# A change to a kernel

A Trainium2 kernel in raw Bass for eight cores. Each change is traced through the code before it is run; then its result is given, and at the end why.

## The inputs

The reference program's inputs, by name, type and shape, before any split over the cores:

~~~text
L0_attn_x: float32 [4, 4096, 1024]
L0_attn_qW: float32 [4, 256, 256]
L0_attn_qb: float32 [4, 256]
L0_attn_kW: float32 [4, 256, 256]
L0_attn_kb: float32 [4, 256]
L0_attn_vW: float32 [4, 256, 256]
L0_attn_vb: float32 [4, 256]
L0_attn_oW: float32 [4, 256, 256]
L0_attn_ob: float32 [4, 256]
L0_attn_J: float32 [1024]
L0_ffn_weight: float32 [1024, 1024]
L0_ffn_bias: float32 [1024]
L1_attn_Wq: float32 [1024, 1024]
L1_attn_bq: float32 [1024]
L1_attn_Wk: float32 [1024, 128]
L1_attn_bk: float32 [128]
L1_attn_Wv: float32 [1024, 128]
L1_attn_bv: float32 [128]
L1_attn_Wo: float32 [1024, 1024]
L1_attn_bo: float32 [1024]
L1_ffn_W_r: float32 [1024, 1024]
L1_ffn_W_k: float32 [1024, 1024]
L1_ffn_W_v: float32 [1024, 1024]
L1_ffn_mu_r: float32 [1024]
L1_ffn_mu_k: float32 [1024]
~~~

## The kernel

This version passes the check below. Parts that the changes do not touch are left out, as marked.

~~~python
import numpy as np
import ml_dtypes
import contextlib
import concourse.bass as bass
import concourse.mybir as mybir
from concourse.bass_utils import run_bass_kernel_spmd
F32 = mybir.dt.float32
BF16 = mybir.dt.bfloat16
F32R = mybir.dt.float32r
I32 = mybir.dt.int32
AF = mybir.ActivationFunctionType
ALU = mybir.AluOpType
AX = mybir.AxisListType
MAGIC = float(np.float32(1.5 * 2 ** 23))
D = 1024
SEQ = 4096
SPAN = 2176
NSL = SPAN // 128
QUAT_TAB = {
    (0, 0): (0, 1), (0, 1): (1, -1), (0, 2): (2, -1), (0, 3): (3, -1),
    (1, 0): (1, 1), (1, 1): (0, 1), (1, 2): (3, -1), (1, 3): (2, 1),
    (2, 0): (2, 1), (2, 1): (3, 1), (2, 2): (0, 1), (2, 3): (1, -1),
    (3, 0): (3, 1), (3, 1): (2, -1), (3, 2): (1, 1), (3, 3): (0, 1),
# ... lines 24 to 36 stand in the diff
        out += [("k", i, 0), ("k", i, 1), ("v", i, 0), ("v", i, 1)]
        if i < NT:
            out += [("q", i, 0), ("q", i, 1)]
    return out
def pv_plan():
    plan, due, last = {}, [], 0
    for m, (T, c, s) in enumerate(STEPS):
        last = max(last, m + (4 if s == 0 and m else 2))
        due.append(last)
    for m, n in enumerate(due):
        plan.setdefault(n, []).append(m)
    return plan
def b_plan():
# ... lines 50 to 113 stand in the diff
PAIR_AT = {"s": 0.0, "mx": 0.4, "ex": 1.38, "tp": 2.22, "pt": 2.93}
HALF_AT = {"pv": (10.29, 10.12), "na": (11.35, 10.59), "o": (13.86, 14.07), "z3": (14.17, 14.65),
           "r": (20.53, 19.33), "sga": (20.92, 21.67), "k": (22.42, 22.64), "relu": (23.77, 23.78),
# ... lines 117 to 120 left out
ENGINE = {"pe": ("s", "tp", "pv", "at", "o", "xt", "r", "k", "v"),
          "dve": ("mx", "na", "z3", "st3", "n3", "u", "st4", "n4"),
          "act": ("ex", "ate", "r3", "xte", "sga", "sg1", "sg2", "relu", "r4"),
          "pool": ("resl", "res", "mix", "sq", "z4"), "sp": ("st",)}
# ... lines 125 to 139 left out
class Counts:
# ... lines 141 to 143 left out
    def handle(self, sem):
        if sem not in self.handles:
            self.handles[sem] = self.stack.enter_context(self.nc.semaphore("S_" + sem))
            self.n[sem] = 0
        return self.handles[sem]
    def up(self, sem, *key, by=1):
        h = self.handle(sem)
        self.n[sem] += by
        self.value[(sem,) + key] = self.n[sem]
        return h, by
    def at(self, sem, *key):
        if self.known and (sem,) + key not in self.known:
            raise KeyError((sem,) + key)
        return self.handle(sem), self.known.get((sem,) + key, 1)
def build_program(known):
    nc = bass.Bass("TRN2", target_bir_lowering=False)
    def din(name, shape, dt=F32):
        return nc.dram_tensor(name, shape, dt, kind="ExternalInput").ap()
# ... lines 162 to 179 left out
    FWD = nc.dram_tensor("FWD", [128, 8 * D], BF16, kind="Internal").ap()
    OBD = nc.dram_tensor("OBD", [1, D], F32, kind="Internal").ap()
    Y2SP = nc.dram_tensor("Y2SP", [SPAN, D], BF16, kind="Internal").ap()
    YOUT = nc.dram_tensor("YOUT", [SPAN, D], F32, kind="ExternalOutput").ap()
    stack = contextlib.ExitStack()
    with (
        nc.sbuf_tensor("TY2", [128, 18496], F32) as TY2t,
        nc.sbuf_tensor("TY3", [128, 18944], F32) as TY3t,
        nc.sbuf_tensor("TE", [128, 20480], BF16) as TEt,
        nc.sbuf_tensor("TX", [128, 5120], F32) as TXt,
        nc.sbuf_tensor("BIASB", [128, 64], F32) as BIASB_t,
        nc.sbuf_tensor("SMALL", [128, 192], F32) as SMALL_t,
# ... lines 192 to 195 left out
    ):
        C = Counts(nc, stack, known)
        up, at = C.up, C.at
        TY2 = TY2t.ap(); TY3 = TY3t.ap(); TE = TEt.ap(); TX = TXt.ap()
        BIASB = BIASB_t.ap(); SMALL = SMALL_t.ap(); PALL = PALL_t.ap(); IDB = IDB_t.ap()
        def bview(t, byte_off, cols):
            return t.bitcast(BF16)[:, byte_off // 2:byte_off // 2 + cols]
        def fview(t, byte_off, cols):
            return t.bitcast(F32)[:, byte_off // 4:byte_off // 4 + cols]
        def PB(b, a, n, dt=None):
            if dt is not None:
                return PALL.bitcast(dt)[:, 1024 * b + a: 1024 * b + a + n]
            return PALL[:, 512 * b + a: 512 * b + a + n]
        def KB(c, a, n, p0=0, np_=128):
# ... lines 210 to 216 stand in the diff
        def QTB(sgn, w, ih, half):
            a = (0 if sgn > 0 else 2048) + (w * 2 + ih) * 256 + half * 128
            return bview(TE, 32768, 4096)[:, a:a + 128]
        VWB = bview(TE, 0, 8 * D)
        VPOS = bview(TY2, 61440, 2048)
        OPOS = bview(TY2, 57344, 2048)
        def OSTG(comp):
            return bview(TY2, 40960 + comp * 4096, 2048)
        VBST = fview(TY2, 36864, 1024)
        OBST = fview(TY2, 32768, 1024)
        OBROW = fview(TY2, 28672, 1024)
        def XA(p, c, a, n):
            if p == 0:
                return bview(TE, 16384, 4096)[:, c * 512 + a:c * 512 + a + n]
# ... lines 231 to 235 left out
        def QS(h, j, n):
            return bview(TY2, 65792 + h * 4096, 2048)[:, j * 512:j * 512 + n]
        WB = bview(TE, 0, 8 * D)
        def EXPS(m):
            return bview(TE, 16384, RING * 1024)[:, (m % RING) * 1024:(m % RING + 1) * 1024]
        OBB = fview(TE, 28672, 1024)
        def QB(c, a, n, p0=0, np_=128):
            return TE[p0:p0 + np_, 16384 + c * 512 + a:16384 + c * 512 + a + n]
        def Z(j):
# ... lines 245 to 256 stand in the diff
        XLAST = bview(TY3, 20480, D)
# ... lines 258 to 264 stand in the diff
        def V1(kc, n=1):
# ... lines 266 to 273 stand in the diff
            return bview(TY2, 51200 + ((8 * t + p) % 9) * 1536, 768)
        def PX(t, p):
            return bview(TY3, 24576 + (p % 4) * 1536, 768)
# ... lines 277 to 284 left out
        XK, SG, KA, AT1 = (bview(TY2, 65792 + 2048 * k, D) for k in range(4))
# ... lines 286 to 290 left out
        def DEN(t, a, n):
            return SMALL[:, (t % 2) * 16 + a:(t % 2) * 16 + a + n]
        def NEGM(t, a, n):
            return SMALL[:, 32 + (t % 2) * 16 + a:32 + (t % 2) * 16 + a + n]
        UNITS = a_units()
        NU = len(UNITS)
# ... lines 297 to 306 stand in the diff
            if j:
                return (T, j - 1)
            return (T - 1, TILES[T - 1][1] // 128 - 1) if T else ("w", 7)
        @block.sync
        def _(y):
            y.dma_start(out=SMALL[:, 0:8], in_=JV).then_inc(*up("jload", by=16))
            y.dma_start(out=SMALL[:, 8:16], in_=KB4).then_inc(*up("kb4", by=16))
            y.dma_start(out=VBST, in_=VBI.broadcast_to([128, D])).then_inc(*up("vbst", by=16))
            y.dma_start(out=SMALL[:, 16:24], in_=QB4).then_inc(*up("qb4", by=16))
            y.dma_start(out=OBST, in_=OBI.broadcast_to([128, D])).then_inc(*up("obst", by=16))
            for comp in range(4):
                y.wait_ge(*at("ostg", comp))
# ... lines 319 to 325 stand in the diff
                                in_=bview(TY2, 65792 + h * 4096, 2048).rearrange("p (c w) -> p c w", w=512)[:, :, 0:w]
                                ).then_inc(*up("qst%d" % h, i, by=16))
            def q_load(T, c):
                a, w = TILES[T]
                y.dma_start(out=QB(c, 0, w), in_=QD[c, :, a:a + w]).then_inc(*up("ql%d" % c, T, by=16))
            y.wait_ge(*at("qst0", NT - 1))
            y.wait_ge(*at("qst1", NT - 1))
            for c in range(8):
                q_load(0, c)
            for dst, src_ap in ((BIASB[:, 32:40], B1Q), (BIASB[:, 40:41], B1K)):
                y.dma_start(out=dst, in_=src_ap).then_inc(*up("b1", by=16))
            y.wait_ge(*at("obd"))
            y.wait_ge(*at("aev", UIDX[("k", 7, 1)], 3))
            y.dma_start(out=OBB, in_=OBD.broadcast_to([128, D])).then_inc(*up("obb", by=16))
            y.wait_ge(*at("aev", NU - 1, 3))
            y.dma_start(out=FBB, in_=FB.broadcast_to([128, D])).then_inc(*up("fbb", by=16))
            def beside(it):
                for name, *k in BP["sp"].get(it, ()):
                    if name == "fw":
                        if k[0] >= 4:
                            y.wait_ge(*at("quant", "w", k[0] - 4))
                        y.dma_start(out=Z(k[0]), in_=FW[128 * k[0]:128 * k[0] + 128, :]
                                    ).then_inc(*up("zl%d" % (k[0] % 4), "w", k[0], by=16))
                    elif name == "fwst":
                        y.wait_ge(*at("tev", "w", 7))
                        y.dma_start(out=FWD, in_=WB).then_inc(*up("fwst", by=16))
                    elif name == "wld":
                        T, which = k
                        y.wait_ge(*at("fwst"))
# ... lines 355 to 368 stand in the diff
                        r0 = TILES[T][0] + 128 * j
                        y.dma_start(out=Z(j), in_=XST[r0:r0 + 128, :]).then_inc(*up("zl%d" % j, T, j, by=16))
                    elif name == "y2":
# ... lines 372 to 382 stand in the diff
                                              ).then_inc(*up("x2_%d" % i, by=16))
            for n in range(NST):
                beside(n)
                T, c, s = STEPS[n]
                if s == SPP[T] - 1 and T + 1 < NT:
                    y.wait_ge(*at("sc", n))
                    q_load(T + 1, c)
            for it in BP["sp"]:
                if it >= NST:
                    beside(it)
            y.wait_ge(*at("y2sp", *LASTB))
            y.dma_start(out=B1BB, in_=B1O.broadcast_to([128, D])).then_inc(*up("b1o", by=16))
            y.dma_start(out=BAND, in_=BANDM).then_inc(*up("band", by=16))
            y.dma_start(out=MU[:, 0:8], in_=MUR).then_inc(*up("mu", by=16))
            y.dma_start(out=MU[:, 8:16], in_=MUK).then_inc(*up("mu", by=16))
            for name, t in CP["sp"]:
                y.wait_ge(*at("n4", t))
                y.dma_start(out=YOUT[128 * t:128 * t + 128, :], in_=Z4(t)).then_inc(*up("yout%d" % (t % 2), t, by=16))
# ... lines 401 to 403 left out
        def _(g):
            def table(dst, W_ap, sem):
                g.dma_start(out=dst.rearrange("p (w h c) -> p w h c", h=2, c=256),
                            in_=W_ap.rearrange("w (h p) c -> p w h c", p=128)).then_inc(*up(sem, by=16))
            def x_load(i):
# ... lines 409 to 411 left out
                if i >= 2:
                    kind = ("q" if i - 2 < NT else "v", i - 2, 1)
                    g.wait_ge(*at("amm", UIDX[kind], 3))
                for c in range(0, 8, 4):
                    g.dma_start(out=dst[:, c:c + 4, :], in_=src[:, c:c + 4, :]).then_inc(*up("x%d" % (i % 2), i, by=16))
# ... lines 417 to 422 left out
            g.dma_start(out=IDB, in_=IDENT).then_inc(*up("idb", by=16))
# ... lines 424 to 437 left out
            def weight(dst, W_ap, sem):
                g.dma_start(out=dst.rearrange("p (c n) -> p c n", c=8), in_=W_ap.rearrange("(c p) n -> p c n", p=128)
                            ).then_inc(*up(sem, by=16))
            def beside(it):
                for name, *k in BP["pool"].get(it, ()):
                    if name == "xb":
# ... lines 444 to 446 left out
                        g.tensor_tensor(Z(j), Z(j), OBB, ALU.add).then_inc(*up("xb", T, j))
                    elif name == "xf":
                        T, j = k
                        g.wait_ge(*at("fbb"))
                        g.wait_ge(*at("quant", T, j))
                        g.tensor_tensor(Z(j), Z(j), FBB, ALU.add).then_inc(*up("xf", T, j))
                    elif name == "w1qkv":
                        g.wait_ge(*at("sc", BASE[4] + 2 * SPP[4] - 1))
                        weight(W1QB, W1Q, "w1q")
                        g.wait_ge(*at("sc", BASE[4] + 3 * SPP[4] - 1))
                        weight(W1KB, W1K, "w1k")
# ... lines 458 to 473 stand in the diff
                if name == "resl":
                    if t >= 2:
                        g.wait_ge(*at("n3", t - 2))
                    else:
                        g.wait_ge(*at("pre", 3, 9))
                    g.dma_start(out=Z3(t), in_=Y2SP[128 * t:128 * t + 128, :]).then_inc(*up("resl%d" % (t % 2), t, by=16))
                elif name == "res":
                    g.wait_ge(*at("b1o"))
                    g.wait_ge(*at("resl%d" % (t % 2), t))
                    g.tensor_tensor(Z3(t), Z3(t), B1BB, ALU.add).then_inc(*up("res", t))
                elif name == "mix":
                    new, old = X3T(t)[:, :, 1:129], X3T(t)[:, :, 0:128]
# ... lines 486 to 492 left out
                    g.tensor_tensor(d3, new, old, ALU.subtract).then_inc(*up("dif", t))
                    g.wait_ge(*at("dif", t))
                    g.wait_ge(*at("mu"))
                    for i, (dst, name_) in enumerate(((XR, "rmm"), (XK, "kmm"))):
# ... lines 497 to 504 left out
                        g.tensor_tensor(dst.rearrange("p (c x) -> p c x", x=128), m3, old, ALU.add
                                        ).then_inc(*up("mix", t, i))
                elif name == "sq":
# ... lines 508 to 513 left out
                    g.tensor_tensor(KA[:, 512 * nh:512 * nh + 512], rl, rl, ALU.mult).then_inc(*up("sq2", t, nh))
                else:
                    g.wait_ge(*at("u", t, 0))
                    g.wait_ge(*at("u", t, 1))
                    g.tensor_tensor(Z4(t), Z4(t), X3(t), ALU.add).then_inc(*up("z4", t))
        @block.scalar
        def _(s):
            s.wait_ge(*at("jred"))
            s.activation(SMALL[:, 32:40], SMALL[:, 24:32], AF.Sin, accum_out=SMALL[:, 40:41]).then_inc(*up("sin"))
# ... lines 523 to 529 stand in the diff
                    s.wait_ge(*at("amm", u, j))
                    if j == 0:
                        s.wait_ge(*at("bias"))
# ... lines 533 to 535 left out
                    s.activation(SQ(h, j, n), PB(4 * (u % 2) + j, 0, n), AF.Square,
                                 bias=BIASB[:, col + oc:col + oc + 1]).then_inc(*up("sq", u, j))
# ... lines 538 to 541 left out
            def rstd_b(name, T, j):
                base = 96 + 16 * j if name == "r1" else 160
                var = SMALL[:, base + 13:base + 14]
# ... lines 545 to 547 left out
                s.activation(var, var, AF.Exp, scale=-0.5).then_inc(*up(name, T, j))
            def beside(it):
                for name, T, j in BP["act"].get(it, ()):
# ... lines 551 to 564 stand in the diff
            s.wait_ge(*at("cv"))
            for m in range(NST):
# ... lines 567 to 573 stand in the diff
                if it >= NST:
                    beside(it)
            s.wait_ge(*at("y2sp", *LASTB))
            for name, t, *k in CP["act"]:
                if name == "ex":
                    p, = k
                    s.wait_ge(*at("mx", t, p))
                    for hh in (0, 1):
                        c = 2 * p + hh
                        if hh == 0 and 8 * t + p >= 4:
                            s.wait_ge(*at("tp", t if p > 3 else t - 1, (p - 4) % 8))
                        op = s.activation(PX(t, p)[:, hh * 384:hh * 384 + 384], PB(2 * (p % 2) + hh, 0, 384), AF.Exp,
                                          bias=NEGM(t, c, 1), scale=1.0, accum_out=DEN(t, 8 * hh + p, 1))
                    op.then_inc(*up("ex", t, p))
                elif name == "pt":
# ... lines 589 to 593 left out
                    s.activation(PT(t, p), PB(4 + tbank[("tp", t, p)], 0, 768, BF16), AF.Copy).then_inc(*up("pt1", t, p))
                elif name == "ate":
# ... lines 596 to 599 left out
                    s.activation(AT1, PB(4 + tbank[("at", t)], 0, D, BF16), AF.Copy).then_inc(*up("ate", t))
# ... lines 601 to 624 left out
                elif name == "relu":
# ... lines 626 to 629 left out
                    s.activation(RL[:, 512 * nh:512 * nh + 512], PB(6 + nh, 0, 512), AF.Relu).then_inc(*up("relu", t, nh))
# ... lines 631 to 638 left out
        def _(v):
            def chain(op):
                op.then_inc(*up("dv", C.n.get("dv", 0)))
                v.wait_ge(C.handle("dv"), C.n["dv"])
# ... lines 643 to 653 left out
            v.tensor_scalar(bview(TE, 28672, 2048), bview(TE, 24576, 2048), -1.0, None, ALU.mult).then_inc(*up("kneg"))
# ... lines 655 to 682 left out
            v.tensor_scalar(BIASB[:, 63:64], PB(4, 0, 1), 0.1 / 1024.0, None, ALU.mult).then_inc(*up("cv"))
# ... lines 684 to 694 left out
            v.tensor_scalar(bview(TE, 36864, 2048), bview(TE, 32768, 2048), -1.0, None, ALU.mult).then_inc(*up("qneg"))
            for u, (kind, i, h) in enumerate(UNITS):
                if kind == "v":
                    for j in range(4):
# ... lines 699 to 707 left out
                        v.tensor_tensor(VB(sub, a, 512), PB(4 * (u % 2) + j, 0, 512), VBB[:, a:a + 512], ALU.add
                                        ).then_inc(*up("aev", u, j))
                    if u == 3:
                        v.wait_ge(*at("opos"))
# ... lines 712 to 718 stand in the diff
                v.wait_ge(*at("sq", u, 3))
                v.tensor_tensor(SQ(h, 2, n), SQ(h, 2, n), SQ(h, 3, n), ALU.add).then_inc(*up("s23", u))
                v.wait_ge(*at("s01", u))
                v.wait_ge(*at("s23", u))
                v.tensor_tensor(SQ(h, 0, n), SQ(h, 0, n), SQ(h, 2, n), ALU.add).then_inc(*up("ssum", u))
                v.wait_ge(*at("rn", u))
                if kind == "q" and i:
                    v.wait_ge(*at("qst%d" % h, i - 1))
                for j in range(4):
                    oc = h + 2 * j
                    dst = KB(oc, 512 * i, n) if kind == "k" else QS(h, j, n)
                    v.scalar_tensor_tensor(dst, PB(4 * (u % 2) + j, 0, n), BIASB[:, col + oc:col + oc + 1], SQ(h, 0, n),
                                           ALU.add, ALU.mult).then_inc(*up("aev", u, j))
            def quant(T, j):
                z = Z(j)
                bmax, scl, rec = SMALL[:, 0:32], SMALL[:, 32:64], SMALL[:, 64:96]
                if T == "w":
                    v.wait_ge(*at("zl%d" % (j % 4), "w", j))
                else:
                    v.wait_ge(*at("n1", T, j))
# ... lines 739 to 757 left out
                op.then_inc(*up("quant", T, j))
                v.wait_ge(*at("quant", T, j))
            def add_stats(name, j, T, mm, base, base_ready):
                for nh in range(2):
# ... lines 762 to 764 left out
                    v.wait_ge(*at(mm, T, j, nh))
                    v.tensor_tensor(zh, PB(4 + nh, 0, 512), zh, ALU.add).then_inc(*up(name, T, j, nh))
                for nh in range(2):
                    v.wait_ge(*at(name, T, j, nh))
                    op = v.bn_stats(SMALL[:, base + 6 * nh:base + 6 * nh + 6], Z(j)[:, nh * 512:nh * 512 + 512])
                chain(op)
                v.bn_aggr(SMALL[:, base + 12:base + 14], SMALL[:, base:base + 12]
                          ).then_inc(*up("r1v" if name == "z1" else "r2v", T, j))
            def beside(it):
                for name, T, j in BP["dve"].get(it, ()):
                    if name == "quant":
                        quant(T, j)
                    elif name == "tev":
                        v.wait_ge(*at("tmm", T, j))
                        src = PB(4, 0, 1024, BF16)
                        if T == "w":
                            v.tensor_copy(WB.rearrange("p (c o) -> p c o", o=D)[:, :, j * 128:j * 128 + 128],
                                          src.rearrange("p (c o) -> p c o", o=128)).then_inc(*up("tev", T, j))
# ... lines 783 to 789 stand in the diff
                    elif name == "n1":
                        v.wait_ge(*at("r1", T, j))
                        v.tensor_scalar(Z(j), Z(j), SMALL[:, 108 + 16 * j:109 + 16 * j],
                                        SMALL[:, 109 + 16 * j:110 + 16 * j], ALU.subtract, ALU.mult
                                        ).then_inc(*up("n1", T, j))
# ... lines 795 to 802 stand in the diff
                            v.memset(V1(0), 0.0)
                            v.memset(V1(1 + NSL), 0.0).then_inc(*up("pads"))
                            v.wait_ge(*at("b1v"))
                        v.wait_ge(*at("pre", T, j))
                        v.tensor_tensor(V1(1 + 4 * T, w // 128).rearrange("p (c d) -> p c d", d=128),
                                        PB(pbank[(T, j)], 0, w).rearrange("p (c d) -> p c d", d=128),
                                        B1VB.unsqueeze(1).broadcast_to([128, w // 128, 128]), ALU.add
# ... lines 810 to 816 stand in the diff
                NM, DN = MQ[:, 0:w], TQ[:, 0:w]
# ... lines 818 to 830 stand in the diff
                for m in PV.get(n, ()):
                    T, c, s = STEPS[m]
                    if s == SPP[T] - 1:
                        att_out(T, c)
            for it in BP["dve"]:
                if it >= NST + 8:
                    beside(it)
            v.wait_ge(*at("y2sp", *LASTB))
            NA_FIRST = 0 if HALF_AT["na"][0] < HALF_AT["na"][1] else 1
            for name, t, *k in CP["dve"]:
# ... lines 841 to 847 left out
                elif name == "pt":
# ... lines 849 to 853 left out
                    v.tensor_copy(PT(t, p), PB(4 + tbank[("tp", t, p)], 0, 768, BF16)).then_inc(*up("pt0", t, p))
# ... lines 855 to 867 left out
                elif name == "z3":
# ... lines 869 to 872 left out
                    v.tensor_tensor(zh, PB(6 + nh, 0, 512), zh, ALU.add).then_inc(*up("z3", t, nh))
# ... lines 874 to 889 left out
                elif name == "n3":
# ... lines 891 to 893 left out
                    v.tensor_scalar(X3(t), Z3(t), SMALL[:, 140:141], SMALL[:, 141:142], ALU.subtract, ALU.mult
                                    ).then_inc(*up("n3", t))
                elif name == "u":
# ... lines 897 to 901 left out
                    v.tensor_tensor(Z4(t)[:, nh * 512:nh * 512 + 512], PB(6 + nh, 0, 512), SG[:, nh * 512:nh * 512 + 512],
                                    ALU.mult).then_inc(*up("u", t, nh))
                else:
                    v.wait_ge(*at("r4", t))
                    v.tensor_scalar(Z4(t), Z4(t), SMALL[:, 156:157], SMALL[:, 157:158], ALU.subtract, ALU.mult
                                    ).then_inc(*up("n4", t))
        @block.tensor
        def _(t):
            t.wait_ge(*at("sin"))
# ... lines 911 to 917 stand in the diff
                    t.wait_ge(*at("kneg"))
                elif u == 1:
                    t.wait_ge(*at("cv"))
                elif kind == "q" and i == 0:
# ... lines 922 to 924 left out
                for j in range(4):
                    if u >= 2:
                        t.wait_ge(*at("aev", u - 2, j))
                    dst = PB(4 * (u % 2) + j, 0, n)
                    for ic in range(8):
                        if kind == "v":
                            lhsT, rhs = XA(i % 2, ic, 128 * (2 * h + j // 2), 128), VWB[:, ic * D + 512 * (j % 2):
                                                                                      ic * D + 512 * (j % 2) + 512]
                        else:
                            w_idx, sgn = QUAT_TAB[(j, ic // 2)]
                            lhsT = (KTB if kind == "k" else QTB)(sgn, w_idx, ic % 2, h)
                            rhs = XA(i % 2, ic, 0, n)
                        op = t.matmul(dst, lhsT, rhs, start=(ic == 0), stop=(ic == 7))
                    op.then_inc(*up("amm", u, j))
            def scores(m):
                T, c, s = STEPS[m]
                w = TILES[T][1]
# ... lines 942 to 946 left out
                for x in range(k):
                    for hh in (0, 1):
                        op = t.matmul(PB(2 * (m % 2) + hh, x * w, w), KB(c, (s * k + x) * 128, 128, 64 * hh, 64),
                                      QB(c, 0, w, 64 * hh, 64), start=True, stop=True, tile_position=(64 * hh, 0))
                op.then_inc(*up("sc", m))
            def pv(m):
# ... lines 953 to 982 stand in the diff
                    bank[4 + nh] = (done, T, j, nh)
            def beside(it):
                for name, T, j, *part in BP["pe"].get(it, ()):
                    if name == "o":
# ... lines 987 to 993 stand in the diff
                        free(4)
                        for c in range(8):
                            op = t.transpose(PB(4, c * 128, 128, BF16), XD[:, c * 128:c * 128 + 128], IDB)
                        op.then_inc(*up("tmm", T, j))
                        bank[4] = ("tev", T, j)
# ... lines 999 to 1011 stand in the diff
                                    op = t.matmul(PB(pbank[(T, j)], 128 * x, 128), X2(T, ic, 128 * x, 128),
                                                  W1VB[:, 128 * ic:128 * ic + 128], start=(ic == 0), stop=(ic == 7))
                                else:
                                    lhsT = (W1KB[:, 128 * ic:128 * ic + 128] if j == 0 else
                                            W1QB[:, D * ic + 128 * (j - 2):D * ic + 128 * (j - 1)])
                                    op = t.matmul(PB(pbank[(T, j)], 0, w), lhsT, X2(T, ic, 0, w),
                                                  start=(ic == 0), stop=(ic == 7))
                        op.then_inc(*up("pre", T, j))
                    else:
# ... lines 1021 to 1027 stand in the diff
                    scores(n)
                if n == 1:
                    t.wait_ge(*at("aev", NU - 1, 3))
                for m in PV.get(n, ()):
                    pv(m)
                beside(n)
            for it in BP["pe"]:
                if it >= NST + 8:
                    beside(it)
# ... lines 1037 to 1044 stand in the diff
                free(6 + nh)
                for ic in range(8):
                    op = t.matmul(PB(6 + nh, 0, 512), lhs[:, 128 * ic:128 * ic + 128],
                                  weight[:, ic * D + nh * 512:ic * D + nh * 512 + 512], start=(ic == 0), stop=(ic == 7))
                op.then_inc(*up(name, t_, nh))
                bank[6 + nh] = done
            for name, t_, *k in CP["pe"]:
                if name == "s":
# ... lines 1053 to 1055 left out
                    for hh in (0, 1):
                        t.matmul(PB(2 * (p % 2) + hh, 0, 384), IDB, BAND, start=True, stop=False)
                    for hh in (0, 1):
                        op = t.matmul(PB(2 * (p % 2) + hh, 0, 384), Q1(p, 128 * t_, 128, 64 * hh, 64),
                                      K1(128 * t_, 384, 64 * hh, 64), start=False, stop=True, tile_position=(64 * hh, 0))
# ... lines 1061 to 1095 left out
                elif name == "o":
                    nh, = k
                    t.wait_ge(*at("ate", t_))
                    t.wait_ge(*at("w1o"))
                    square("omm1", t_, nh, AT1, W1OB, ("z3", t_, nh))
                elif name == "r":
                    nh, = k
                    t.wait_ge(*at("mix", t_, 0))
                    t.wait_ge(*at("wr"))
# ... lines 1105 to 1181 left out
~~~

## The check

Each version is built for the chip and then run in the instruction-level simulator with its race detector on. The run must end, and the outputs must be finite and agree with the reference within bounds. A version can fail by a data race, a semaphore race, a deadlock, NaN or inf, wrong values, a read of memory that it has not written, or a refusal by the build. The simulator fills memory that was never written with NaN and refuses most reads of bytes that still belong to an earlier tile.

## Change 1, to the kernel above

~~~diff
--- before.py
+++ after.py
@@ -24,13 +24,15 @@
 }
 BIAS_SGN = np.array([[1, -1, -1, -1], [1, 1, 1, -1], [1, -1, 1, 1], [1, 1, -1, 1]],
                     np.float32)
-TILES = [(0, 512), (512, 512), (1024, 512), (1536, 512), (2048, 128)]
+TILES = [(2048, 128), (0, 512), (512, 512), (1024, 512), (1536, 512)]
 NT = len(TILES)
 STEPS = [(T, c, s) for T, (a, w) in enumerate(TILES) for c in range(8) for s in range(32 * w // 512)]
 NST = len(STEPS)
 SPP = [32 * w // 512 for a, w in TILES]
 BASE = [sum(8 * SPP[t] for t in range(T)) for T in range(NT + 1)]
 RING = 6
+def q_tile(i):
+    return (i + 1) % NT
 def a_units():
     out = []
     for i in range(8):
@@ -50,64 +52,89 @@
     plan = {e: {} for e in ("pe", "dve", "act", "pool", "sp")}
     def put(e, it, *what):
         plan[e].setdefault(it, []).append(what)
-    def chunk(T, j, o, b, e1, e2):
+    def chunk(T, j, o, b, d):
         put("pool", o, "xb", T, j)
         for i in range(8):
-            put("pe", o + i, "o", T, j, i)
-        put("dve", o + 9, "z1", T, j)
-        put("act", o + min(14, e1 - 1), "r1", T, j)
-        put("dve", o + e1, "n1", T, j)
+            put("pe", o + d * i, "o", T, j, i)
+        z = o + 7 * d + 2
+        put("dve", z, "z1", T, j)
+        put("act", z + 2 + 2 * d, "r1", T, j)
+        put("dve", z + 3 + 3 * d, "n1", T, j)
         put("dve", b, "quant", T, j)
         put("pool", b + 8, "xf", T, j)
         put("pe", b + 10, "t", T, j)
         put("dve", b + 11, "tev", T, j)
         for i in range(8):
-            put("pe", b + 13 + i, "f", T, j, i)
-        put("dve", b + 22, "z2", T, j)
-        put("act", b + min(27, e2 - 1), "r2", T, j)
-        put("dve", b + e2, "n2", T, j)
-        put("sp", b + e2, "y2", T, j)
+            put("pe", b + 13 + d * i, "f", T, j, i)
+        z = b + 13 + 7 * d + 2
+        put("dve", z, "z2", T, j)
+        put("act", z + 3 + d, "r2", T, j)
+        put("dve", z + 2 + 3 * d, "n2", T, j)
+        put("sp", z + 2 + 3 * d, "y2", T, j)
     for k in range(8):
-        b = 8 + 16 * k
+        b = BASE[1] + 6 + 16 * k
         put("dve", b, "quant", "w", k)
         put("pe", b + 10, "t", "w", k)
         put("dve", b + 11, "tev", "w", k)
         put("sp", max(b - 60, 0), "fw", k)
-    put("sp", 140, "fwst")
-    put("sp", 150, "wld", 0, "o")
+    B = BASE[1] + 134
+    put("sp", B, "fwst")
+    put("sp", B + 2, "wld", 0, "o")
+    put("sp", B, "xld", 0, 0)
+    chunk(0, 0, B + 16, B + 42, 1)
+    put("sp", B + 25, "wld", 0, "f")
+    put("sp", B + 65, "wld", 1, "o")
     for j in range(4):
-        put("sp", 160, "xld", 0, j)
-    for T in range(1, NT):
+        put("sp", B + 71 if j == 0 else B, "xld", 1, j)
+    for T in range(2, NT):
         B = BASE[T]
-        if TILES[T][1] == 512:
-            for j, o in enumerate((10, 20, 36, 46)):
-                chunk(T - 1, j, B + o, B + 72 + 32 * j, 18, 33)
-            put("sp", B + 56, "wld", T - 1, "f")
-            put("sp", B + 192, "wld", T, "o")
-            for j in range(4):
-                put("sp", B + 106 + 32 * j, "xld", T, j)
-        else:
-            for j, o in enumerate((4, 12, 20, 28)):
-                chunk(T - 1, j, B + o, B + 34 + 20 * j, 14, 27)
-            put("sp", B + 37, "wld", T - 1, "f")
-            put("sp", B + 116, "wld", T, "o")
-            put("sp", B + 62, "xld", T, 0)
-    put("pool", BASE[NT - 1] + 17, "w1qkv")
-    put("pool", NST + 12, "w1o")
-    E = BASE[NT] + 58
-    put("pool", E + 41, "wr")
-    chunk(NT - 1, 0, E, E + 20, 14, 27)
-    put("sp", E + 9, "wld", NT - 1, "f")
-    for i in range(4):
-        put("sp", NST + 5 * i if i < 3 else E, "x2", i)
-        e = NST + 14 + 8 * i if i < 3 else E + 35
+        for j in range(4):
+            chunk(T - 1, j, B + 4 + 16 * j, B + 72 + 32 * j, 2)
+            put("sp", B + 110 + 32 * j, "xld", T, j)
+        put("sp", B + 67, "wld", T - 1, "f")
+        put("sp", B + 196, "wld", T, "o")
+    L = NT - 1
+    B = BASE[L]
+    put("pool", B + 66, "w1qkv")
+    put("sp", B + 220, "x2", 4)
+    for i in range(2):
+        put("sp", B + 230, "x2", i)
+    E = NST + 8
+    put("sp", E, "x2", 2)
+    put("sp", E + 2, "wld", L, "f")
+    put("pool", E + 30, "w1o")
+    put("pool", E + 90, "wr")
+    def prep(i, e, d):
         for oc in range(10):
-            put("pe", e + oc, "pre", i, oc)
-            put("dve" if oc == 1 else "act", e + oc, "prev", i, oc)
-    put("sp", E + 50, "x2", 4)
-    for oc in range(10):
-        put("pe", E + 60 + oc, "pre", 4, oc)
-        put("dve" if oc == 1 else "act", E + 60 + oc, "prev", 4, oc)
+            put("pe", e + d * oc, "pre", i, oc)
+            put("dve" if oc == 1 else "act", e + d * oc + 0.5, "prev", i, oc)
+    def last(j, o, n1, q, t, z2, n2):
+        put("pool", NST - 8 + 2 * j, "xb", L, j)
+        for i in range(8):
+            put("pe", o + 0.1 * i, "o", L, j, i)
+        put("dve", o + 2, "z1", L, j)
+        put("act", o + 2.6, "r1", L, j)
+        put("dve", n1, "n1", L, j)
+        put("dve", q, "quant", L, j)
+        put("pool", q + 8, "xf", L, j)
+        put("pe", q + 8.6, "t", L, j)
+        put("dve", t, "tev", L, j)
+        for i in range(8):
+            put("pe", t + 0.6 + 0.1 * i, "f", L, j, i)
+        put("dve", z2, "z2", L, j)
+        put("act", z2 + 3, "r2", L, j)
+        put("dve", n2, "n2", L, j)
+        put("sp", n2, "y2", L, j)
+    last(0, E + 0, E + 10, E + 12, E + 25, E + 36.2, E + 51)
+    last(1, E + 5, E + 25.2, E + 27, E + 38.5, E + 52.5, E + 65.2)
+    last(2, E + 18, E + 37.5, E + 42, E + 53, E + 65.5, E + 70.2)
+    last(3, E + 24.7, E + 52, E + 56.3, E + 66.5, E + 71, E + 75)
+    prep(4, E + 7.5, 1.0)
+    prep(0, E + 19.5, 1.75)
+    prep(1, E + 37.2, 1.75)
+    prep(2, E + 55, 1.75)
+    put("sp", E + 76, "x2", 3)
+    prep(3, E + 82, 1.75)
     for e in plan:
         plan[e] = {it: plan[e][it] for it in sorted(plan[e])}
     return plan
@@ -210,7 +237,7 @@
             return TY3.bitcast(BF16)[p0:p0 + np_, c * SEQ + a:c * SEQ + a + n]
         def VB(sub, a, n):
             return TY2.bitcast(BF16)[:, sub * D + a:sub * D + a + n]
-        ONEB = bview(TY2, 65536, 64)
+        ONEB = bview(TY2, 65536, 32)
         def KTB(sgn, w, ih, half):
             a = (0 if sgn > 0 else 2048) + (w * 2 + ih) * 256 + half * 128
             return bview(TE, 24576, 4096)[:, a:a + 128]
@@ -245,12 +272,17 @@
             return TX[:, (j % 4) * 1024:(j % 4 + 1) * 1024]
         FBB = TX[:, 4096:5120]
         def ATT(T, c):
-            k = (8 * T + c) % 10 * 512 if T < NT - 1 else 1024 + 128 * c
+            k = (8 * T + c - 8) % 10 * 512 if T else 4096 + 128 * c
             return bview(TY3, 65536, 5120)[:, k:k + TILES[T][1]]
         TQ = fview(TY2, 65792, 512)
         MQ = fview(TY2, 67840, 512)
         XD = bview(TY2, 69888, 1024)
         XDT = bview(TY2, 71936, 1024)
+        def Y2O(T, j):
+            return XDT if T < NT - 1 else bview(TY2, 51200 + 2048 * j, 1024)
+        FWB = bview(TY2, 34816, 8 * D)
+        def WFF(T):
+            return WB if T < NT - 1 else FWB
         W1QB = bview(TY3, 0, 8 * D)
         W1KB = bview(TY3, 16384, D)
         W1VB = bview(TY3, 18432, D)
@@ -258,7 +290,7 @@
         B1VB = fview(TY3, 22528, 128)
         def X2(i, ic, a, n):
             t = bview(TY3, 24576 + 8192 * i, 4096) if i < 4 else XLAST
-            w = TILES[i][1]
+            w = 512 if i < 4 else 128
             return t[:, ic * w + a:ic * w + a + n]
         def K1(a, n, p0=0, np_=128):
             return TY3.bitcast(BF16)[p0:p0 + np_, 28672 + a:28672 + a + n]
@@ -266,8 +298,8 @@
             return bview(TE, 32768 + kc * 256, n * 128)
         def Q1(c, a, n, p0=0, np_=128):
             return TY2.bitcast(BF16)[p0:p0 + np_, c * SPAN + a:c * SPAN + a + n]
-        W1OB = bview(TY2, 34816, 8 * D)
-        WRB = bview(TE, 0, 8 * D)
+        W1OB = bview(TE, 0, 8 * D)
+        WRB = bview(TY2, 34816, 8 * D)
         WKB = bview(TE, 16384, 8 * D)
         WVB = bview(TY3, 0, 8 * D)
         def PT(t, p):
@@ -297,10 +329,13 @@
         UIDX = {u: i for i, u in enumerate(UNITS)}
         PV = pv_plan()
         BP = b_plan()
-        pbank = {(i, oc): (10 * i + oc) % 4 for i in range(NT) for oc in range(10)}
+        PREP = [(i, oc) for i in (4, 0, 1, 2, 3) for oc in range(10)]
+        pbank = {w: n % 4 for n, w in enumerate(PREP)}
         CP = c_plan()
         tbank = {w: n % 2 for n, w in enumerate(w for w in CP["pe"] if w[0] in ("tp", "at", "xt"))}
         LASTB = (NT - 1, TILES[-1][1] // 128 - 1)
+        def weights_read(m):
+            return m if TILES[STEPS[m][0]][1] == 128 else m | 1
         def prev_chunk(T, j):
             if T == "w":
                 return ("w", j - 1) if j else None
@@ -319,7 +354,8 @@
                 y.dma_start(out=WOD[:, comp * 2048:(comp + 1) * 2048], in_=OSTG(comp)).then_inc(*up("wost", by=16))
             y.wait_ge(*at("obrow"))
             y.dma_start(out=OBD, in_=OBROW[0:1, :]).then_inc(*up("obd", by=16))
-            for i, (a, w) in enumerate(TILES):
+            for i in range(NT):
+                a, w = TILES[q_tile(i)]
                 for h in range(2):
                     y.wait_ge(*at("aev", UIDX[("q", i, h)], 3))
                     y.dma_start(out=QD[h:8:2, :, a:a + w].rearrange("c p w -> p c w"),
@@ -355,14 +391,14 @@
                         if which == "o":
                             y.wait_ge(*at("wost"))
                             if T:
-                                y.wait_ge(*at("fmm", T - 1, 3, 1))
+                                y.wait_ge(*at("fmm", T - 1, TILES[T - 1][1] // 128 - 1, 1))
                             y.dma_start(out=WB, in_=WOD).then_inc(*up("wld", T, which, by=16))
                         else:
-                            y.wait_ge(*at("omm", T, TILES[T][1] // 128 - 1, 1))
-                            y.dma_start(out=WB, in_=FWD).then_inc(*up("wld", T, which, by=16))
+                            y.wait_ge(*(at("omm", T, TILES[T][1] // 128 - 1, 1) if T < NT - 1 else at("pv", NST - 1)))
+                            y.dma_start(out=WFF(T), in_=FWD).then_inc(*up("wld", T, which, by=16))
                     elif name == "xld":
                         T, j = k
-                        if T:
+                        if T > 1 or T == 1 and j == 0:
                             y.wait_ge(*at("n2", T - 1, j))
                         else:
                             y.wait_ge(*at("quant", "w", 4 + j))
@@ -372,11 +408,11 @@
                         T, j = k
                         r0 = TILES[T][0] + 128 * j
                         y.wait_ge(*at("n2", T, j))
-                        y.dma_start(out=Y2SP[r0:r0 + 128, :], in_=XDT).then_inc(*up("y2sp", T, j, by=16))
+                        y.dma_start(out=Y2SP[r0:r0 + 128, :], in_=Y2O(T, j)).then_inc(*up("y2sp", T, j, by=16))
                     elif name == "x2":
                         i, = k
-                        a, w = TILES[i]
-                        y.wait_ge(*at("y2sp", i, w // 128 - 1))
+                        a, w = TILES[q_tile(i)]
+                        y.wait_ge(*at("y2sp", q_tile(i), w // 128 - 1))
                         y.wait_ge(*at("sc", BASE[4] + (4 + i if i < 4 else 3) * SPP[4] - 1))
                         y.dma_start_transpose((bview(TY3, 24576 + 8192 * i, 4096) if i < 4 else XLAST
                                                ).rearrange("p (c n) -> p c n", n=w), Y2SP[a:a + w, :]
@@ -458,16 +494,16 @@
                         weight(W1VB, W1V, "w1v")
                         g.dma_start(out=B1VB, in_=B1V.broadcast_to([128, 128])).then_inc(*up("b1v", by=16))
                     elif name == "w1o":
-                        g.wait_ge(*at("pvf", NT - 1, 7))
+                        g.wait_ge(*at("omm", NT - 1, 3, 1))
                         weight(W1OB, W1O, "w1o")
                     else:
-                        g.wait_ge(*at("fmm", NT - 1, 0, 1))
+                        g.wait_ge(*at("fmm", NT - 1, 3, 1))
                         weight(WRB, WRT, "wr")
             for it in BP["pool"]:
                 beside(it)
             g.wait_ge(*at("y2sp", *LASTB))
             weight(WKB, WKT, "wk")
-            g.wait_ge(*at("pre", NT - 1, 9))
+            g.wait_ge(*at("pre", 3, 9))
             weight(WVB, WVT, "wv")
             g.memset(X3T(1)[:, :, 128:129], 0.0).then_inc(*up("x3zero"))
             for name, t, *k in CP["pool"]:
@@ -523,7 +559,7 @@
             for u, (kind, i, h) in enumerate(UNITS):
                 if kind == "v":
                     continue
-                n = 512 if kind == "k" else TILES[i][1]
+                n = 512 if kind == "k" else TILES[q_tile(i)][1]
                 col = 8 if kind == "k" else 0
                 for j in range(4):
                     oc = h + 2 * j
@@ -551,14 +587,14 @@
                     if name != "prev":
                         rstd_b(name, T, j)
                         continue
-                    a, w = TILES[T]
+                    a, w = TILES[q_tile(T)]
                     s.wait_ge(*at("pre", T, j))
                     s.wait_ge(*at("b1"))
                     if j == 0:
                         dst, col = K1(128 + a, w), 40
                     else:
                         dst, col = Q1(j - 2, a, w), 30 + j
-                        if T == 0 and j == 2:
+                        if (T, j) == PREP[2]:
                             s.wait_ge(*at("pvf", NT - 1, 7))
                     s.activation(dst, PB(pbank[(T, j)], 0, w), AF.Identity, bias=BIASB[:, col:col + 1]
                                  ).then_inc(*up("prev", T, j))
@@ -567,7 +603,7 @@
                 beside(m)
                 s.wait_ge(*at("sc", m))
                 if m >= RING:
-                    s.wait_ge(*at("pv", m - RING))
+                    s.wait_ge(*at("pv", weights_read(m - RING)))
                 s.activation(EXPS(m), PB(2 * (m % 2), 0, 1024), AF.Exp, bias=BIASB[:, 63:64], scale=0.125
                              ).then_inc(*up("exp", m))
             for it in BP["act"]:
@@ -712,7 +748,7 @@
                         for comp in range(4):
                             big_weight(OSTG(comp), OPOS, comp).then_inc(*up("ostg", comp))
                     continue
-                n = 512 if kind == "k" else TILES[i][1]
+                n = 512 if kind == "k" else TILES[q_tile(i)][1]
                 col = 8 if kind == "k" else 0
                 v.wait_ge(*at("sq", u, 1))
                 v.tensor_tensor(SQ(h, 0, n), SQ(h, 0, n), SQ(h, 1, n), ALU.add).then_inc(*up("s01", u))
@@ -783,7 +819,7 @@
                         else:
                             p = prev_chunk(T, j)
                             if p[0] != "w":
-                                v.wait_ge(*at("y2sp", *p))
+                                v.wait_ge(*(at("y2sp", *p) if p[0] < NT - 1 else at("fmm", *p, 1)))
                             v.tensor_copy(XDT, src).then_inc(*up("tev", T, j))
                     elif name == "z1":
                         add_stats("z1", j, T, "omm", 96 + 16 * j, ("xb", T, j))
@@ -795,8 +831,8 @@
                     elif name == "z2":
                         add_stats("z2", j, T, "fmm", 160, ("xf", T, j))
                     elif name == "prev":
-                        w = TILES[T][1]
-                        if T == 0:
+                        w = TILES[q_tile(T)][1]
+                        if (T, j) == PREP[1]:
                             v.wait_ge(*at("sc", NST - 1))
                             v.memset(K1(0, 128), 0.0)
                             v.memset(K1(128 + SPAN, 128), 0.0)
@@ -810,7 +846,7 @@
                                         ).then_inc(*up("prevv", T, j))
                     elif name == "n2":
                         v.wait_ge(*at("r2", T, j))
-                        v.tensor_scalar(XDT, Z(j), SMALL[:, 172:173], SMALL[:, 173:174], ALU.subtract, ALU.mult
+                        v.tensor_scalar(Y2O(T, j), Z(j), SMALL[:, 172:173], SMALL[:, 173:174], ALU.subtract, ALU.mult
                                         ).then_inc(*up("n2", T, j))
             def att_out(T, c):
                 w = TILES[T][1]
@@ -818,13 +854,20 @@
                 m = BASE[T] + (c + 1) * SPP[T] - 1
                 v.wait_ge(*at("pv", m))
                 v.tensor_copy(NM, PB(6, 0, w)).then_inc(*up("pvn", T, c))
-                v.tensor_copy(DN, PB(7, 0, w)).then_inc(*up("pvf", T, c))
+                chain(v.tensor_copy(DN, PB(7, 0, w)))
+                for q in range(4):
+                    other = 32 * (q ^ 1)
+                    op = v.tensor_tensor(DN[32 * q:32 * q + 32, :], PB(7, 0, w)[other:other + 32, :],
+                                         DN[32 * q:32 * q + 32, :], ALU.add)
+                op.then_inc(*up("pvf", T, c))
                 v.wait_ge(*at("pvf", T, c))
                 chain(v.reciprocal(DN, DN))
-                old = 8 * T + c - 10 if T < NT - 1 else 8 * (T - 2)
-                if old >= 0:
+                old = 8 * T + c - 10
+                if T == 2 and c < 2:
+                    v.wait_ge(*at("omm", 0, 0, 1))
+                elif old >= 8:
                     v.wait_ge(*at("omm", old // 8, TILES[old // 8][1] // 128 - 1, 1))
-                v.tensor_tensor(ATT(T, c)[:, 0:w], NM, DN, ALU.mult).then_inc(*up("att", T, c))
+                v.tensor_tensor(ATT(T, c), NM, DN, ALU.mult).then_inc(*up("att", T, c))
                 v.wait_ge(*at("att", T, c))
             for n in range(NST + 8):
                 beside(n)
@@ -911,7 +954,7 @@
             t.wait_ge(*at("vset"))
             t.matmul(PB(4, 0, 1), ONEF, SMALL[:, 40:41], start=True, stop=True).then_inc(*up("csum"))
             for u, (kind, i, h) in enumerate(UNITS):
-                n = TILES[i][1] if kind == "q" else 512
+                n = TILES[q_tile(i)][1] if kind == "q" else 512
                 if kind == "k" and h == 0:
                     t.wait_ge(*at("x%d" % (i % 2), i))
                 if u == 0:
@@ -953,30 +996,40 @@
                 T, c, s = STEPS[m]
                 w = TILES[T][1]
                 k = 512 // w
+                first, last = s == 0, s == SPP[T] - 1
                 t.wait_ge(*at("exp", m))
-                if s == 0 and m:
-                    t.wait_ge(*at("pvf", T if c else T - 1, (c - 1) % 8))
+                if first and m:
+                    t.wait_ge(*at("pvn", T if c else T - 1, (c - 1) % 8))
                 for x in range(k):
-                    first, last = s == 0 and x == 0, s == SPP[T] - 1 and x == k - 1
                     for hh in (0, 1):
-                        t.matmul(PB(6, 0, w)[64 * hh:64 * hh + 64, :], VB(s * k + x, (2 * c + hh) * 64, 64),
-                                 EXPS(m)[:, hh * 512 + x * w:hh * 512 + x * w + w],
-                                 start=first, stop=last, tile_position=(0, 64 * hh))
+                        op = t.matmul(PB(6, 0, w)[64 * hh:64 * hh + 64, :], VB(s * k + x, (2 * c + hh) * 64, 64),
+                                      EXPS(m)[:, hh * 512 + x * w:hh * 512 + x * w + w],
+                                      start=(first and x == 0), stop=(last and x == k - 1), tile_position=(0, 64 * hh))
+                if k == 1:
+                    sums = [(m - 1, 0, m, 0)] if s % 2 else []
+                else:
+                    sums = [(m, x, m, x + 1) for x in range(0, k, 2)]
+                for n, (m0, x0, m1, x1) in enumerate(sums):
+                    if n == 0 and s < 2 and m > 1:
+                        t.wait_ge(*at("pvf", T if c else T - 1, (c - 1) % 8))
                     for hh in (0, 1):
-                        op = t.matmul(PB(7, 0, w)[64 * hh:64 * hh + 64, :], ONEB,
-                                      EXPS(m)[:, hh * 512 + x * w:hh * 512 + x * w + w],
-                                      start=first, stop=last, tile_position=(0, 64 * hh))
+                        for par, (mm, x) in enumerate(((m0, x0), (m1, x1))):
+                            a = 64 * hh + 32 * par
+                            op = t.matmul(PB(7, 0, w)[a:a + 32, :], ONEB,
+                                          EXPS(mm)[:, hh * 512 + x * w:hh * 512 + x * w + w],
+                                          start=(s < 2 and k == 1 or first and x0 == 0),
+                                          stop=(last and x1 == k - 1), tile_position=(0, a))
                 op.then_inc(*up("pv", m))
             bank = {4: ("aev", NU - 1, 0), 5: ("aev", NU - 1, 1)}
             def free(b):
                 if bank[b]:
                     t.wait_ge(*at(*bank[b]))
-            def product(name, T, j, i, lhs, done):
+            def product(name, T, j, i, lhs, weight, done):
                 nh = i // 4
                 if i % 4 == 0:
                     free(4 + nh)
                 for ic in (2 * (i % 4), 2 * (i % 4) + 1):
-                    op = t.matmul(PB(4 + nh, 0, 512), lhs(ic), WB[:, ic * D + nh * 512:ic * D + nh * 512 + 512],
+                    op = t.matmul(PB(4 + nh, 0, 512), lhs(ic), weight[:, ic * D + nh * 512:ic * D + nh * 512 + 512],
                                   start=(ic == 0), stop=(ic == 7))
                 if i % 4 == 3:
                     op.then_inc(*up(name, T, j, nh))
@@ -987,7 +1040,8 @@
                         if part[0] == 0:
                             t.wait_ge(*at("wld", T, "o"))
                             t.wait_ge(*at("att", T, 7))
-                        product("omm", T, j, part[0], lambda ic: ATT(T, ic)[:, 128 * j:128 * j + 128], "z1")
+                        product("omm", T, j, part[0], lambda ic: ATT(T, ic)[:, 128 * j:128 * j + 128],
+                                WB, "z1")
                     elif name == "t":
                         t.wait_ge(*at("quant", T, j))
                         t.wait_ge(*at("idb"))
@@ -999,13 +1053,14 @@
                     elif name == "pre":
                         if j == 0:
                             t.wait_ge(*at("x2_%d" % T))
-                        if T == 0 and j < 3:
+                        n = PREP.index((T, j))
+                        if n < 3:
                             t.wait_ge(*at(("w1k", "w1v", "w1q")[j]))
-                        if 10 * T + j >= 4:
-                            t.wait_ge(*at("prevv" if j == 5 else "prev", T if j > 3 else T - 1, (j - 4) % 10))
-                        elif j == 0:
+                        if n >= 4:
+                            t.wait_ge(*at("prevv" if PREP[n - 4][1] == 1 else "prev", *PREP[n - 4]))
+                        elif n == 0:
                             t.wait_ge(*at("exp", NST - 1))
-                        w = TILES[T][1]
+                        w = TILES[q_tile(T)][1]
                         for x in range(w // 128 if j == 1 else 1):
                             for ic in range(8):
                                 if j == 1:
@@ -1021,7 +1076,7 @@
                         if part[0] == 0:
                             t.wait_ge(*at("wld", T, "f"))
                             t.wait_ge(*at("tev", T, j))
-                        product("fmm", T, j, part[0], lambda ic: XDT[:, 128 * ic:128 * ic + 128], "z2")
+                        product("fmm", T, j, part[0], lambda ic: XDT[:, 128 * ic:128 * ic + 128], WFF(T), "z2")
             t.wait_ge(*at("aev", NU - 2, 3))
             for n in range(NST + 8):
                 if n < NST:
@@ -1037,8 +1092,8 @@
             t.wait_ge(*at("y2sp", *LASTB))
             t.wait_ge(*at("band"))
             t.wait_ge(*at("pads"))
-            t.wait_ge(*at("prev", NT - 1, 9))
-            t.wait_ge(*at("prevv", NT - 1, 1))
+            t.wait_ge(*at("prev", 3, 9))
+            t.wait_ge(*at("prevv", 3, 1))
             bank[6] = ("pvf", NT - 1, 7)
             bank[7] = ("pvf", NT - 1, 7)
             def square(name, t_, nh, lhs, weight, done):
~~~

### Trace

1. Hunks in order.
 - `TILES` puts (2048,128) first; `q_tile` maps q/prep index i to tile (i+1)%5.
 - `b_plan` is rewritten, with fractional keys past NST.
 - `ONEB` has 32 columns. ATT slots, `Y2O`, `FWB`/`WFF` (TY2 34816..51200), W1OB and WRB move. `PREP` and `weights_read` are new, and `pbank` is redefined.
 - SP: q stores, `wld` waits, `xld`, `y2`, `x2`. Pool: w1o, wr, wv waits.
 - ACT: `prev` and the exp ring wait. DVE: tev wait, pads, n2, `att_out` with a cross-quadrant add.
 - PE: `pv` sums in bank 7, `product` weights, `pre` order, phase C entry waits.

2. Numbers: SPP = 8,32,32,32,32; BASE = 0,64,320,576,832,1088; NST = 1088; E = 1096. The PE and DVE loops handle integer keys below 1096, then `it >= NST+8`. E+0.0 is 1096 and falls in the second part. ACT's fractional keys all lie above NST. No item is dropped.

3. Can `pv` read stale exponentials? For k==1, odd s reads `EXPS(m-1)` and `EXPS(m)`. Exp m waits `pv((m-6)|1)`, at most m-5, which covers the odd reader. Scores(n) needs exp(n-2), hence at most pv(n-7), due by n-3, so no cycle forms.

4. Bank 7 accumulation: a = 64hh+32par, one quadrant per group. `start` is true at s==1 (k==1) or at s==0, x0==0 (k==4). The Trainium skill's PSUM page says `first_mm` clears bank × written quadrants, so the four groups stay apart. `stop` falls at s=31 or at s=7, x1=3. Bank 7 is first rewritten at s==1 (or s==0 for k==4) after `pvf`; bank 6 after `pvn`. For m = 0 and 1 the `aev NU-1` wait at n==1 comes before any pv.

5. `att_out`: DN is copied through `chain`, then each quadrant q adds PB(7) rows of q^1. DN[0:32] becomes even+odd, and DN[32:64] odd+even. One input is PSUM and one SBUF, at 32-aligned starts, so there are not two SBUF inputs in different quadrants. The last add carries `pvf`, waited before the reciprocal. Legal and correct.

6. ATT: T=0 sits at 4096+128c, inside slots 8 and 9. T=1 uses slots 0..7. T=2 c=0,1 use 8,9 and wait `omm(0,0,1)`. T=2 c=2 has old=8, so it waits omm(1,3,1), issued at B+18+48 = B+66, well before that att_out near B+98. The last column is 5120. Closed.

7. Chunk (0,0): o at 214..221, wld f at 223 after omm, quant 240, f 253..260, n2 267. `wld(1,"o")` at 263 waits fmm(0,0,1); xld(1,0) at 269 waits n2(0,0). xld(1,1..3) wait quant w 5..7, the previous users of those Z slots. For T≥2, fmm(T-1,3) is at B+195 and wld at B+196. In order.

8. Could the tail deadlock on bank 4? o3 (E+24.7) waits tev0 (E+25); DVE before that needs from PE nothing later than pre(0,1) at E+21.25 and omm2 at E+18.7. t1 (35.6) waits z2(0) at 36.2, fed by f0 (26.3) and xf0 (20). t2 (50.6) waits z2(1) at 52.5; n2(0) there needs r2 at 39.2, behind prev(1,0) at 37.7, behind pre at 37.2. t3 (64.9) waits z2(2) at 65.5, behind n2(1) and r2 at 55.5. No cycle. Pool's w1o at E+30 needs omm3 at 25.4.

9. x2 addresses: X2(i) covers K chunk 3+i and waits sc of chunk 3+i in T=4; XLAST lies in chunk 2 and waits chunk 2. `x2 4` waits y2sp(0,0), `x2 3` waits y2sp(4,3). V1 and pads wait `sc NST-1` at PREP[1]; Q1 waits `pvf(4,7)` at PREP[2]. w1k, w1v and w1q match n = 0,1,2. Closed.

10. `y2sp` in the tail: tev(4,j) for j>0 now waits fmm instead of y2sp, so up to four stores on one semaphore may be in flight. Targets `Y2O(4,j)` = 51200+2048j are distinct, and only (4,3), the full total, is waited for afterwards. y2sp(3,3) is waited by tev(4,0) and by SP's `x2 2` before y2(4,0) issues. Closed by the total being the only later value.

11. `wld` in the tail. Old: every "f" load waited `omm(T,last,1)`, and omm is issued only after PE's `t.wait_ge(*at("wld", T, "o"))`, so one load on this semaphore had been consumed before the next was issued. New for T=4: `at("pv", NST-1)`. Data: FWB overwrites V at TY2 34816..51200, not read after pv(NST-1), so the bytes are safe, and WB is no longer the target. What about the counter?

12. Counter values: (T,o),(T,f) for T=0..3 give 128; `wld(4,"o")` ends at 144, `wld(4,"f")` at 160. SP issues `wld(4,"o")` at BASE[4]+196 = 1028 and `wld(4,"f")` at E+2 = 1098. SP in between waits n2(3,3), `y2sp` values up to y2sp(3,3), sc values, fwst and pv(1087). Does any of these follow completion of `wld(4,"o")`? PE's first wait on it is at `o`, part 0, key E+0, after pv(1087) in PE order. pv(1087) depends on exp, sc, pvn and pvf. DVE's ATT waits reach only omm(3,...). None of them waits for its count on `wld`.

13. So after pv(1087), SP may issue the second load while PE is still to wait for 144. Same issuing queue is no closure: the Trainium skill's DMA page says completion is not FIFO per issuing engine and that two DMAs in flight sharing a semaphore can fill each other's count. Were both in flight, PE's wait for 144 could be met by part or all of the FWD load's 16, whereupon omm(4,0) would read WB with no order against its load. About 70 steps separate them in time, so values would likely be right. Elsewhere the kernel uses `zl%d`, `ql%d`, `x2_%d` or an intervening wait to avoid exactly this.

14. Remaining: wr waits fmm(4,3,1), the last FWB reader; w1o waits omm(4,3,1), the last WB reader; WVB waits pre(3,9), the last prep in the new order. Where B1BB, BAND and MU lie is in left-out lines, so nothing is claimed about them.

15. Weighing: arithmetic, buffers and progress hold as printed. The one suspected defect is the unordered pair of increments on `wld` around PE's wait for 144, absent on no schedule if the dropped `omm` edge was the only one. The forecast is that the detector reports a semaphore race, with a pass possible if it judges only by actual timing.

Verdict before the run: it fails with a semaphore race (chance of passing: 30 in 100).

### Result

The version passed the check.

## Why change 1 passed

A near version deadlocked:

~~~text
DeadlockException: Deadlock detected!
simulate(): machine quiescent with 5 timeline(s) still parked — deadlock:
  Core 0: PL waits for PE, PE waits for DVE, DVE waits for PL.
  Core 0: PL is stuck at I-484 (EventSemaphore, just before kernel.py:475): S_fmm (Sem133) is 30 and must be >= 34. PE I-22795 (Matmult, kernel.py:1032) would add 1, but comes 37 instructions after I-22758, where PE is stuck; 3 more instructions would add to it.
[cut]
~~~

From that version to this one:

~~~diff
--- before.py
+++ after.py
@@ -103,6 +103,6 @@
     put("sp", E, "x2", 2)
     put("sp", E + 2, "wld", L, "f")
-    put("pool", E + 3, "w1o")
-    put("pool", E + 30, "wr")
+    put("pool", E + 30, "w1o")
+    put("pool", E + 90, "wr")
     def prep(i, e, d):
         for oc in range(10):
~~~

The riskiest place is the Pool queue in the tail. `wr` waits for `at("fmm", NT - 1, 3, 1)`, and Pool also issues the four `xf` adds that `z2` needs.

The near version had `put("pool", E + 30, "wr")`. By `put("pool", q + 8, "xf", L, j)`, the adds stand at E+20, E+35, E+50 and E+64.3, so `wr` stood ahead of `xf` 1, 2 and 3.

The `fmm` count is two per chunk: 2 + 24 = 26 before the last tile and 34 after it. The message's 30 means chunks (4,0) and (4,1) were multiplied. The message names engines for the other two links. The blocked instructions are likely PE at `free(4)` for `t` 2 (E+50.6), waiting for `z2` of (4,1), and DVE there, waiting for `xf` 1 behind Pool's wait for 34.

This version's `put("pool", E + 90, "wr")` follows `xf` 3, so the cycle is gone. The near `w1o` at E+3 did not stop the run: its `omm` wait needs no `xf`, and Pool, which takes its work in order, had got past it to the wait for 34. The rule is in-order issue per queue, as the message shows: each of the three engines is parked on another.

The trace in hindsight. Steps 11 to 13 and 15 led to the wrong verdict. They found that `at("pv", NST - 1)` does not wait for the `wld` load of (4,"o"), and took a missing edge as likely to be reported. The printed plan separates the loads: keys 1028 and 1098, with SP waiting for pv(1087) before the second. So the first had likely landed. "Absent on no schedule" in step 15 is false: an early count needs both loads in flight, and SP issues the second only after waiting for y2sp(3,3), a store issued on the same queue after the first load; both use all 16 engines, and the Trainium skill's DMA page says an engine's semaphore increment lands only after every earlier write from that engine. The passing version keeps the two loads ordered, though the `omm` wait is gone. How the detector judged it is not shown, and an early count on a chip is not run.

Step 14 looked at `wr` only as a last-reader question, and step 8 checked Pool only for `w1o` and `xf` 0. Neither placed `wr` at E+90 against `xf` at E+35, E+50 and E+64.3, the order the near run turned on. The other recounted numbers hold.

To carry over. When a weight load's wait is moved to a later product, list the other work behind it on the same queue and check that none of it feeds that product. A semaphore shared by two loads gives an early count only if the second is issued before the first has fully landed. Distance in the plan makes that unlikely but orders nothing.
